# A change to a kernel

A Trainium2 kernel in raw Bass. Each change is traced through the code before it is run; then its result is given, and at the end why.

## The inputs

From the reference program:

~~~python
kernel_name = 'mk_macaron_d1_jaxref_r8_d6a8ef'
~~~

The reference program's inputs, by name, type and shape:

~~~text
L0_attn_x: float32 [8, 512, 128]
L0_attn_w_qkv: float32 [128, 384]
L0_attn_w_out: float32 [128, 128]
L0_attn_b_out: float32 [128]
L0_attn_gamma: float32 [128]
L0_attn_beta: float32 [128]
L0_ffn_ln_gamma: float32 [128]
L0_ffn_ln_beta: float32 [128]
L0_ffn_fc1_q: int32 [128, 512]
L0_ffn_fc1_scales: float32 [1, 512]
L0_ffn_fc1_bias: float32 [512]
L0_ffn_fc2_q: int32 [512, 128]
L0_ffn_fc2_scales: float32 [4, 128]
L0_ffn_fc2_bias: float32 [128]
~~~

## The kernel

This version passes the check below. Parts that the changes do not touch are left out, as marked.

~~~python
from contextlib import ExitStack
import concourse.bass as bass
from concourse import mybir
F32 = mybir.dt.float32
F32R = mybir.dt.float32r
I32 = mybir.dt.int32
ACT = mybir.ActivationFunctionType
ALU = mybir.AluOpType
P = 128
B, S, D = 8, 512, 128
H, HD = 16, 8
F = 512
TT = S // P
FT = F // P
HG = 4
NG = H // HG
NP, PH = NG // 2, 2 * HG
STEPS = NG * TT
ROW = P // HG
SLOTS = ROW // HD
QK_SCALES = (HD ** -0.5, 1.0)
VW = P // HG
HW = VW // 2
QB = S // VW
LN_EPS = 1e-5
KERN_EPS = 1e-6
ZERO_POINT = 128.0
FIRST_FILLS = ["hT", "fc1.0", "fc1.1", "fc1.2", "fc1.3", "fc2", "uT", "v", "k", "q"]
PRE_FILLS = ["hT", "fc1.0", "fc1.1", "fc1.2", "fc1.3", "fc2", "uT", "k", "q", "v"]
BESIDE = ["load_x", "xr", "x1_beta", "u_bias"]
POST_FILLS = ["hT", "fc1.0", "fc1.1", "fc1.2", "fc1.3", "fc2"]
FIRST_PARTS = [("k0", 0), ("q0", 0), ("q0", 1), ("k0", 1)]
PE_FIRST = [
    "warm_up.8", "weights.b1", "first.hT.0", "first.fc1.0.0", "first.fc1.1.0", "first.hT.1", "first.low.0.0",
    "first.fc1.2.0", "first.fc1.3.0", "first.low.1.0", "first.low.2.0", "first.low.3.0",
    "first.fc1.0.1", "first.low.0.1", "first.fc1.1.1", "first.low.1.1", "first.fc1.2.1", "first.low.2.1",
    "first.fc1.3.1", "first.low.3.1", "first.fc2.0.0",
    "first.fc2.0.1", "first.fc2.1.0", "first.fc2.2.0", "first.fc2.3.0", "first.fc2.1.1", "first.fc2.2.1",
    "first.fc2.3.1", "warm_up.7", "first.uT.0", "first.k0.0", "first.uT.1", "first.q0.0", "first.q0.1", "first.v.0",
    "first.k0.1"
]
PE_START = [
    (["first.v.1", "first.k.1"], []),
    (["first.q.1"], ["pre.hT@1"]),
    ([], []),
    (["pre.fc1.0@1"], []),
    (["pre.fc1.1@1"], []),
    (["pre.fc1.2@1"], []),
    (["pre.fc1.3@1"], []),
    (["pre.fc2.0@1"], ["pre.fc2.1@1"]),
    (["pre.fc2.2@1", "pre.fc2.3@1"], []),
    ([], []),
    ([], []),
    ([], ["pre.uT@1"]),
    ([], ["pre.k@1"]),
    ([], ["pre.q@1"]),
    ([], ["pre.v@1"]),
    (["pre.hT@2"], []),
]
PE_ORDER = [
# ... lines 61 to 72 left out
    ([], ["pre.k@1", "post.fc1.1@-1"]),
    ([], ["pre.q@1", "post.fc1.2@-1"]),
    ([], ["pre.v@1"]),
    (["post.fc1.3@-1", "pre.hT@2"], []),
]
BARE_STEPS = (3, 4, 5, 6, 7, 8, 10)
PE_LAST = ([], [
    "post.fc2.0@-2", "post.fc2.1@-2", "post.fc2.2@-2", "last.op.0@-1", "last.op.1@-1", "post.fc2.3@-2", "warm_up.23@-1",
    "last.hT.0@-1", "last.fc1.0.0@-1", "last.fc1.1.0@-1", "last.fc1.2.0@-1", "last.hT.1@-1", "last.fc1.3.0@-1",
    "last.low.0.0@-1", "last.low.1.0@-1", "last.low.2.0@-1", "last.low.3.0@-1", "last.fc1.0.1@-1", "last.fc1.1.1@-1",
    "last.low.0.1@-1", "last.fc1.2.1@-1", "last.low.1.1@-1", "last.fc1.3.1@-1", "last.low.2.1@-1", "last.low.3.1@-1",
    "last.fc2.0.0@-1", "last.fc2.0.1@-1", "last.fc2.1.0@-1", "last.fc2.2.0@-1", "last.fc2.1.1@-1", "last.fc2.3.0@-1",
    "last.fc2.2.1@-1", "last.fc2.3.1@-1"
])
ACT_FIRST = [
    "weights.w1_hi", "first.hT.0", "first.hT.1", "first.fc1.0.1", "first.fc1.1.1",
    "first.fc1.2.1", "first.fc1.3.1", "first.uT.0", "first.t_u.0", "first.uT.1", "first.k0.0", "first.q0.0",
    "first.t_u.1", "first.q0.1", "first.v.0", "first.k0.1"
]
ACT_START = [
    ["first.v.1", "first.k.1"],
    ["first.q.1"],
    ["pre.hT@1", "pre.load_x@2"],
    ["pre.fc1.0@1"],
    ["pre.fc1.1@1"],
    ["pre.fc1.2@1"],
    ["pre.fc1.3@1"],
    [],
    [],
    [],
    [],
    ["pre.uT@1"],
    ["pre.k@1"],
    ["pre.q@1"],
# ... lines 107 to 109 left out
ACT_ORDER = [
# ... lines 111 to 127 left out
ACT_LAST = [
# ... lines 129 to 131 left out
DVE_FIRST = [
    "weights.slots", "first.x_stats.0", "first.x_stats.1", "weights.w1", "first.x_apply.0", "weights.w1_lo",
    "first.x_apply.1", "first.hT.0", "weights.b1", "first.hT.1", "weights.w2", "weights.w_qkv", "first.xr.1",
    "pre.x_stats@1", "first.x1.0", "first.x1_stats.0", "first.x1.1", "first.x1_stats.1", "first.u_apply.0",
    "first.u_apply.1", "first.uT.0", "first.uT.1", "first.k0.0", "first.q0.0", "first.q0.1", "first.k0.1"
]
DVE_START = [
    ["first.k_lo.1"],
    ["first.q_lo.1"],
    ["pre.hT@1"],
    [],
    ["pre.x_stats@2"],
    [],
    [],
    [],
    ["pre.x1@1"],
    ["pre.x1_stats@1"],
    [],
    [],
    ["oT.0", "den.0", "pre.k_lo@1"],
    ["pre.q_lo@1"],
    ["a.0"],
    ["pre.hT@2"],
]
DVE_ORDER = [
# ... lines 157 to 173 left out
DVE_LAST = [
# ... lines 175 to 179 left out
POOL_FIRST = [
# ... lines 181 to 183 left out
POOL_START = [
# ... lines 185 to 187 left out
POOL_ORDER = [
# ... lines 189 to 204 left out
]
POOL_LAST = [
    "last.y_stats.0@-1", "last.y_stats.1@-1", "last.x2_stats.0@-1", "last.x2_stats.1@-1", "last.mix@-1"
]
def heads_of(g):
    return slice(PH * (g // 2) + g % 2, PH * (g // 2 + 1), 2)
def tasks(b, names):
    for entry in names:
        name, _, offset = entry.partition("@")
        stage, _, what = name.partition(".")
        batch = b + int(offset or 0)
        if 0 <= batch < B and ((stage, batch) not in (("pre", 0), ("post", B - 1)) or what in BESIDE):
            yield stage, what, batch
def build(nc, x, w_qk, w_v, w_out, fc1_q, fc2_q, fc2_scales, columns, lines, out):
    x_rows = x.rearrange("b (p t) d -> b p t d", t=TT)
    out_rows = out.rearrange("b (p t) d -> b p t d", t=TT)
    with ExitStack() as ctx:
        def sb(name, shape, dtype=F32):
            return ctx.enter_context(nc.sbuf_tensor(name, shape, dtype))
        def psum(name, shape):
            return ctx.enter_context(nc.psum_tensor(name, shape, F32))
        def sem(name):
            return ctx.enter_context(nc.semaphore(name))
# ... lines 228 to 233 left out
        wqk_hi, wqk_lo = sb("wqk_hi", [P, 4, D], F32R), sb("wqk_lo", [P, 4, D], F32R)
# ... lines 235 to 257 left out
            def x(self, b):
                return self.two_x[b % len(self.two_x)]
            def n(self, fill):
                return self.fills.index(fill) + 1
            def n_at_edge(self, fill):
                return (FIRST_FILLS if self.fills is PRE_FILLS else self.fills).index(fill) + 1
# ... lines 264 to 277 left out
        pre, post = Stage("pre", PRE_FILLS, 2), Stage("post", POST_FILLS, 1)
        norm_x, norm_x1 = Norm("norm_x", True), Norm("norm_x1", False)
        norm_y, norm_x2 = Norm("norm_y", False), Norm("norm_x2", True)
        def cols_of(h):
            return slice(S // 2 * h, S // 2 * (h + 1))
        def tiles_of(h):
            return range(TT // 2 * h, TT // 2 * (h + 1))
        def rows_in(h):
            return slice(TT // 2 * h, TT // 2 * (h + 1))
        def half_bank(st, h):
            return ((pre, post) if st is pre else (post, pre))[h].bank
        def turn_bank(st, h):
            return half_bank(pre, h) if st is pre else (pre.bank, o_bank[0])[h]
        def of_half(first, whole, h, b):
            return (first, 1) if h == 0 else (whole, b + 1)
        def filled(st, h, fill):
            n = st.n_at_edge(fill)
            return (st.full_a, n) if h == 0 else (st.full, len(st.fills) * (0 if st is pre else B - 1) + n)
        def emptied(st, h, fill):
            if st is post and fill.startswith("fc1"):
                return last_silu, int(fill[-1]) + 1
            if st is post and h == 1:
                return last_free, ("hT", "fc2").index(fill) + 1
            if h == 1 or fill.startswith("fc1"):
                return st.free, len(st.fills) * (0 if st is pre else B - 1) + st.n_at_edge(fill)
            return st.free_a, st.n_at_edge(fill) - (FT if fill != "hT" else 0)
        def free_before(st, b, fill):
            return len(st.fills) * b + st.n(fill) - 1
        def first_bank(i, h):
            return scores[1][:, h, cols_of(h)] if i == 0 else (scores[0][:, 0, :], o_bank[0])[h][:, cols_of(h)]
        def first_high(i):
            return (post.t_hi, post.t_lo)[i]
        def copied(g, b):
            return 64 * (b + 1 if g > 0 else b)
# ... lines 312 to 314 left out
        qk_parts = [sb("q_parts", [P, 2, S], F32R), sb("k_parts", [P, 2, S], F32R)]
# ... lines 316 to 318 left out
        probs = sb("probs", [P, 2, HG, S])
# ... lines 320 to 326 left out
        scores = [psum(f"scores{i}", [P, 2, S]) for i in range(2)]
# ... lines 328 to 334 left out
        w1_ready, w2_ready, wqkv_ready = sem("w1_ready"), sem("w2_ready"), sem("wqkv_ready")
        ident_ready, ident_zero, warm_ready, v_ready = sem("ident_ready"), sem("ident_zero"), sem("warm_ready"), sem("v_ready")
        x_loaded = [sem(f"x_loaded{i}") for i in range(2)]
        high_in = [sem("q_high_in"), sem("k_high_in")]
        qk_in = [sem(f"qk_in{g}") for g in range(NG)]
        slots_link, slots_ready = sem("slots_link"), sem("slots_ready")
        first_made, first_high_in, first_in = sem("first_made"), sem("first_high_in"), sem("first_in")
        v_in, v_in_a = sem("v_in"), sem("v_in_first_half")
        u_rows, u_rows_by_t, u_hi_in, u_lo_in = (sem("u_rows"), sem("u_rows_by_t"), sem("u_hi_in"),
                                                  sem("u_lo_in"))
        last_silu, last_free = sem("last_silu"), sem("last_bank_free_second_half")
        u_hi_a, u_lo_a, x_loaded_a = sem("u_hi_first_half"), sem("u_lo_first_half"), sem("x_loaded_first_half")
        op_a, y_a, y_link_a, x2_a = (sem("op_first_half"), sem("y_first_half"), sem("y_link_first_half"),
                                     sem("x2_first_half"))
        scores_done = [sem(f"scores_done{i}") for i in range(2)]
        probs_done = [sem(f"probs_done{i}") for i in range(2)]
        pv_done = sem("pv_done")
        o_read, a_done, aT_in = sem("o_read"), sem("a_done"), sem("aT_in")
        op_done, y_done = sem("op_done"), sem("y_done")
        norm_link = sem("norm_link")
        x1_beta_in, u_bias_in = sem("x1_beta_in"), sem("u_bias_in")
        y_link, yn_in, yg_in, x2_done = sem("y_link"), sem("yn_in"), sem("yg_in"), sem("x2_done")
        out_stored = sem("out_stored")
        block = ctx.enter_context(nc.Block())
        def rows_to(op, g, first):
            return op[first::2, g, :].bitcast(F32)
        def rows_of(i, parts, g):
            return qk_parts[i][ROW * g:ROW * (g + 1), parts, :].bitcast(F32)
# ... lines 363 to 398 left out
        def _(pe):
            mm, transpose = nc.tensor.matmul, nc.tensor.transpose
            def next_fill(st, b, fill):
                if free_before(st, b, fill) > 0:
                    pe.wait_ge(st.free, free_before(st, b, fill))
            def warm_up(n):
                for _ in range(n):
                    mm(o_bank[1][:, 0:P], ident[:, :], ident[:, :], start=True, stop=True)
            def keep_warm(n):
                pe.wait_ge(pre.free, len(PRE_FILLS) * B)
                for _ in range(n):
                    mm(pre.bank[:, 0:P], ident[:, :], ident[:, :], start=True, stop=True)
            def transposes(st, b, rows, done):
                pe.wait_ge(done, b + 1)
                for t in range(TT):
                    last = transpose(st.bank[:, P * t:P * (t + 1)], rows[:, t, :], ident[:, :])
                last.then_inc(st.full, 1)
            def by_tokens(into, tokens, t, w, start, stop):
                for j in range(HG):
                    part = slice(P * t + VW * j, P * t + VW * (j + 1))
                    last = mm(into[VW * j:VW * (j + 1), P * t:P * (t + 1)], tokens[:, part], w, start=start, stop=stop)
                return last
            def two_products(into, w_hi, w_lo, t_hi):
                mm(into, w_hi, t_hi, start=True, stop=False)
                mm(into, w_lo, t_hi, start=False, stop=False)
            def ffn(st, b, what):
# ... lines 425 to 438 left out
                elif what.startswith("fc2"):
                    f = int(what[-1])
                    if f == 0:
                        next_fill(st, b, "fc2")
                    pe.wait_ge(st.free, len(st.fills) * b + st.n(f"fc1.{f}"))
                    for t in range(TT):
                        last = by_tokens(st.bank, st.y[:, f, :], t, w2[:, f, :], f == 0 and t == 0, f == FT - 1 and t == TT - 1)
                    if f == FT - 1:
                        last.then_inc(st.full, 1)
            def step_scores(b, s):
                g, kt = divmod(s, TT)
# ... lines 450 to 452 left out
                    pe.wait_ge(first_in, 4)
                if kt == 0 and copied(g, b) > 0:
                    pe.wait_ge(qk_in[g], copied(g, b))
                for j in range(2):
                    for i in range(2):
                        if STEPS * b + s > 0:
                            pe.wait_ge(probs_done[i], 2 * STEPS * b + 2 * s - 1 + j)
                        rows = slice(ROW * (2 * i + j), ROW * (2 * i + j + 1))
                        mm(scores[i][:, j, :], k_op[rows, g, P * kt:P * (kt + 1)], q_op[rows, g, :],
                           start=True, stop=True).then_inc(scores_done[i], 1)
            def step_values(b, s):
                g, kt = divmod(s, TT)
                pair, odd = divmod(g, 2)
# ... lines 466 to 471 left out
                        pe.wait_ge(first_in, 4)
                    if g == 2 and b == 0:
                        pe.wait_ge(*emptied(pre, 1, "k"))
                    if not odd and NP * b + pair - 1 > 0:
                        pe.wait_ge(o_read, NP * b + pair - 1)
                for i in range(2):
                    pe.wait_ge(probs_done[i], 2 * STEPS * b + 2 * s + 2)
                for j in range(HG):
                    last = mm(o_bank[pair][VW * j:VW * (j + 1), :], v_op[:, kt, heads_of(g).start + 2 * j, :],
                              probs[:, s % 2, j, :], start=(odd == 0 and kt == 0), stop=(odd == 1 and kt == TT - 1))
                last.then_inc(pv_done, 1)
            def task(stage, what, b):
                if stage == "pre":
# ... lines 485 to 488 left out
                    elif what in ("q", "k"):
# ... lines 490 to 493 left out
                        pe.wait_ge(u_lo_in, b + 1)
                        mm(pre.bank[:, :], wqk_hi[:, i, :], pre.t_lo[:, :], start=False, stop=True).then_inc(pre.full, 1)
                    elif what == "v":
                        pe.wait_ge(pre.free, per * b + pre.n("uT"))
                        next_fill(pre, b, "v")
                        for t in range(TT):
# ... lines 500 to 515 left out
            def edge(st, b, what, h):
                cols, into = cols_of(h), half_bank(st, h)
                done = st.full if h else st.full_a
                if what in ("hT", "uT"):
# ... lines 520 to 524 left out
                    for t in tiles_of(h):
# ... lines 526 to 529 left out
                        last = transpose(turn_bank(st, h)[:, P * t:P * (t + 1)], rows[:, t, :], ident[:, :])
                    last.then_inc(done, 1)
                elif what.startswith("fc1"):
                    f = int(what[-1])
                    weights, to = slice(P * f, P * (f + 1)), scores[f // 2][:, f % 2, cols]
                    pe.wait_ge(*of_half(st.t_hi_a, st.t_hi_in, h, b))
                    if st is pre:
                        pe.wait_ge(w1_ready, 1)
                    else:
                        for i in range(2):
                            pe.wait_ge(probs_done[i], 2 * STEPS * B)
                    two_products(to, w1_hi[:, weights], w1_lo[:, weights], st.t_hi[:, cols])
                elif what.startswith("low"):
                    f = int(what[-1])
                    weights, to = slice(P * f, P * (f + 1)), scores[f // 2][:, f % 2, cols]
                    pe.wait_ge(*emptied(st, h, "hT"))
                    mm(to, w1_hi[:, weights], st.t_lo[:, cols], start=False, stop=True).then_inc(done, 1)
                elif what.startswith("fc2"):
                    f = int(what[-1])
# ... lines 549 to 551 left out
                    if st is post and f == 0 and h == 0:
                        pe.wait_ge(post.free, len(post.fills) * b)
                    elif st is post and f == 0:
                        pe.wait_ge(*emptied(post, 0, "hT"))
# ... lines 556 to 558 left out
                    if f == FT - 1:
                        last.then_inc(done, 1)
                elif what in ("q0", "k0"):
                    i = "qk".index(what[0])
                    pe.wait_ge(wqkv_ready, 1)
                    pe.wait_ge(*emptied(pre, 1, "fc1.3"))
                    pe.wait_ge(b1_ready, 1)
                    pe.wait_ge(*of_half(u_hi_a, u_hi_in, h, b))
                    two_products(first_bank(i, h), wqk_hi[:, 2 + i, :], wqk_lo[:, 2 + i, :], pre.t_hi[:, cols])
                    pe.wait_ge(*of_half(u_lo_a, u_lo_in, h, b))
                    mm(first_bank(i, h), wqk_hi[:, 2 + i, :], pre.t_lo[:, cols], start=False, stop=True).then_inc(first_made, 1)
                elif what in ("q", "k"):
                    i = "qk".index(what)
                    to = all_heads[i][:, :]
                    if what == "q":
                        pe.wait_ge(*emptied(pre, 1, "v"))
                    two_products(to, wqk_hi[:, i, :], wqk_lo[:, i, :], pre.t_hi[:, :])
                    mm(to, wqk_hi[:, i, :], pre.t_lo[:, :], start=False, stop=True).then_inc(done, 1)
                elif what == "v":
                    pe.wait_ge(wv_loaded, 16)
                    pe.wait_ge(*emptied(pre, h, "uT"))
                    for t in tiles_of(h):
                        last = by_tokens(into, t_u, t, wv[:, :], True, True)
                    last.then_inc(done, 1)
                elif what == "op":
                    pe.wait_ge(wo_loaded, 16)
                    pe.wait_ge(aT_in, b + 1)
                    if h == 0:
                        pe.wait_ge(pre.free, len(PRE_FILLS) * B)
                    for t in tiles_of(h):
                        last = by_tokens((pre.bank, o_bank[0])[h], aT, t, wo[:, :], True, True)
                    last.then_inc(op_done if h else op_a, 1)
            def bias_of_beta():
                pe.wait_ge(cols_loaded, 16)
                pe.wait_ge(w_link, 1)
                for f in range(FT):
                    last = mm(o_bank[0][:, f:f + 1], w1[:, P * f:P * (f + 1)], be_col, start=True, stop=True)
                last.then_inc(b1_added, 1)
            def work(b, names):
                for stage, what, tb in tasks(b, names):
                    if stage == "warm_up":
                        warm_up(int(what))
                    elif what == "b1":
                        bias_of_beta()
                    elif stage in ("first", "last"):
                        edge(pre if stage == "first" else post, tb, what[:-2], int(what[-1]))
                    else:
                        task(stage, what, tb)
# ... lines 607 to 624 left out
        def _(act):
            activation = nc.scalar.activation
            act.dma_start(pre.x(0)[:, rows_in(0), :], x_rows[0][:, rows_in(0), :]).then_inc(x_loaded_a, 16)
            act.dma_start(col_consts[:, :], columns.rearrange("(p n) -> p n", p=P)).then_inc(cols_loaded, 16)
            act.dma_start(rows4[:, :, :], lines.unsqueeze(0).to_broadcast([P, 4, D])).then_inc(rows_loaded, 16)
            def ffn(st, b, what):
                per = len(st.fills)
                if what == "hT":
                    act.wait_ge(st.full, per * b + st.n("hT"))
                    activation(st.t_hi[:, :], st.bank[:, :], ACT.Copy).then_inc(st.t_hi_in, 1)
                elif what.startswith("fc1"):
                    f = int(what[-1])
                    act.wait_ge(st.full, per * b + st.n(what))
                    activation(st.y[:, f, :], st.bank[:, :], ACT.Silu, bias=b1_sum[:, f:f + 1],
                               scale=s1_col[:, f:f + 1]).then_inc(st.free, 1)
            def task(stage, what, b):
                if stage == "pre":
                    per = len(PRE_FILLS)
                    if what == "uT":
                        act.wait_ge(pre.full, per * b + pre.n("uT"))
                        activation(pre.t_hi[:, :], pre.bank[:, :], ACT.Copy).then_inc(u_hi_in, 1)
                        activation(t_u[:, :], pre.bank[:, :], ACT.Copy).then_inc(pre.free, 1)
                    elif what in ("q", "k"):
                        i = "qk".index(what)
                        if what == "k" and b > 0:
                            for g in range(NG):
                                if copied(g, b - 1) > 0:
                                    act.wait_ge(qk_in[g], copied(g, b - 1))
                        act.wait_ge(pre.full, per * b + pre.n(what))
                        activation(qk_parts[i][:, 0, :], pre.bank[:, :], ACT.Copy, scale=QK_SCALES[i]).then_inc(high_in[i], 1)
                    elif what == "v":
                        if b > 0:
# ... lines 657 to 679 left out
            def edge(st, b, what, h):
# ... lines 681 to 685 left out
                elif what.startswith("fc1"):
# ... lines 687 to 690 left out
                    activation(st.y[:, f, :], scores[f // 2][:, f % 2, :], ACT.Silu, bias=b1_sum[:, f:f + 1],
                               scale=s1_col[:, f:f + 1]).then_inc(done, 1)
                elif what == "uT":
                    act.wait_ge(*filled(pre, h, "uT"))
                    activation(pre.t_hi[:, cols], into[:, cols], ACT.Copy).then_inc(u_hi_in if h else u_hi_a, 1)
                elif what == "t_u":
                    act.wait_ge(*of_half(u_lo_a, u_lo_in, h, b))
                    activation(t_u[:, cols], into[:, cols], ACT.Copy).then_inc(done, 1)
                elif what in ("q0", "k0"):
                    i = "qk".index(what[0])
                    act.wait_ge(slots_ready, 2)
                    act.wait_ge(first_made, FIRST_PARTS.index((what, h)) + 1)
                    activation(first_high(i)[:, cols], first_bank(i, h), ACT.Copy, scale=sign_slot[:, i:i + 1]
                               ).then_inc(first_high_in, 1)
                elif what in ("q", "k"):
                    i = "qk".index(what)
                    act.wait_ge(*filled(pre, 1, what))
                    activation(qk_parts[i][:, 0, :], all_heads[i][:, :], ACT.Copy, scale=QK_SCALES[i]).then_inc(high_in[i], 1)
                elif what == "v":
                    act.wait_ge(*filled(pre, h, "v"))
                    activation(v_rows[:, rows_in(h), :], into[:, cols].rearrange("p (t d) -> p t d", d=D), ACT.Copy
                               ).then_inc(done, 1)
                elif what == "store":
                    act.wait_ge(*emptied(post, h, "fc2"))
                    act.dma_start(out_rows[b][:, rows_in(h), :], o_rows[:, rows_in(h), :]).then_inc(out_stored, 16)
            def prepare_w1_hi():
                act.wait_ge(w_link, 1)
                act.wait_ge(cols_loaded, 16)
                activation(w1_hi[:, :], w1[:, :], ACT.Copy, scale=g_col).then_inc(w_link, 1)
            def work(b, names):
                for stage, what, tb in tasks(b, names):
                    if stage == "weights":
                        prepare_w1_hi()
                    elif stage in ("first", "last"):
                        edge(pre if stage == "first" else post, tb, what[:-2], int(what[-1]))
                    else:
                        task(stage, what, tb)
            act.wait_ge(warm_ready, 1)
            activation(warm[:, 1:2], warm[:, 0:1], ACT.Silu)
            work(0, ACT_FIRST)
            for b in range(B):
                for s, beside in enumerate(ACT_ORDER if b > 0 else ACT_START):
                    if STEPS * b + s - 1 > 0:
                        act.wait_ge(pv_done, STEPS * b + s - 1)
                    for j in range(2):
                        act.wait_ge(scores_done[0], 2 * STEPS * b + 2 * s + j + 1)
                        activation(probs[:, s % 2, j, :], scores[0][:, j, :], ACT.Relu).then_inc(probs_done[0], 1)
                    work(b, beside)
            work(B, ACT_LAST)
            act.wait_ge(out_stored, 16 * (B + 1))
        @block.vector
        def _(dve):
            v = nc.vector
            def prepare_slots():
                dve.wait_ge(ident_ready, 1)
                by_slot = ident[:, :].rearrange("p (r c) -> p r c", c=SLOTS)
                v.tensor_reduce(low_slot[:, 0:1], by_slot[:, :, 1::2], mybir.AxisListType.XY, ALU.add)
                v.tensor_reduce(low_slot[:, 1:2], by_slot[:, :, 2:4], mybir.AxisListType.XY, ALU.add).then_inc(slots_link, 1)
                dve.wait_ge(slots_link, 1)
                for i in range(2):
                    v.tensor_scalar(sign_slot[:, i:i + 1], low_slot[:, i:i + 1], 2.0 * QK_SCALES[i], -QK_SCALES[i],
                                    ALU.mult, ALU.add).then_inc(slots_ready, 1)
                dve.wait_ge(slots_ready, 2)
                v.tensor_scalar(low_slot[:, 0:1], low_slot[:, 0:1], QK_SCALES[0], None, ALU.mult
                                ).then_inc(slots_ready, 1)
            def prepare_w1():
                dve.wait_ge(w1_loaded, 16)
                v.tensor_scalar(w1[:, :], w1_int[:, :], -ZERO_POINT, None, ALU.add).then_inc(w_link, 1)
            def prepare_w1_lo():
                dve.wait_ge(w_link, 2)
                v.scalar_tensor_tensor(w1_lo[:, :], w1[:, :], g_col, w1_hi[:, :].bitcast(F32),
                                       ALU.mult, ALU.subtract).then_inc(w1_ready, 1)
            def prepare_b1():
                dve.wait_ge(b1_added, 1)
                dve.wait_ge(cols_loaded, 16)
                v.tensor_tensor(b1_sum[:, :], o_bank[0][:, 0:FT], s1_col, ALU.mult).then_inc(b1_link, 1)
                dve.wait_ge(b1_link, 1)
                v.tensor_tensor(b1_sum[:, :], b1_sum[:, :], b1_col, ALU.add).then_inc(b1_ready, 1)
            def prepare_w2():
                dve.wait_ge(w2_loaded, 32)
                v.tensor_scalar(w2[:, :, :], w2_int[:, :, :], 0.25, -0.25 * ZERO_POINT, ALU.mult, ALU.add).then_inc(w2_link, 1)
                dve.wait_ge(w2_link, 1)
                v.tensor_tensor(w2[:, :, :], w2[:, :, :], s2_rows[:, :, :], ALU.mult).then_inc(w2_ready, 1)
            def prepare_qkv():
                dve.wait_ge(wqkv_loaded, 16)
                v.tensor_copy(wqk_hi[:, :, :], wqk[:, :, :]).then_inc(wqk_link, 1)
                dve.wait_ge(wqk_link, 1)
                v.tensor_tensor(wqk_lo[:, :, :], wqk[:, :, :], wqk_hi[:, :, :].bitcast(F32), ALU.subtract
                                ).then_inc(wqkv_ready, 1)
            def row_stats(norm, b, rows):
                for t in range(TT):
                    last = v.bn_stats(norm.stats[:, t, :], rows[:, t, :])
                last.then_inc(norm.counted, 1)
                dve.wait_ge(norm.counted, b + 1)
                if b > 0:
                    dve.wait_ge(norm.shift_in, b)
                    if norm.twice:
                        dve.wait_ge(norm.mix_in, 2 * b)
                for t in range(TT):
                    last = v.bn_aggr(norm.mv[:, t, :], norm.stats[:, t, :])
                last.then_inc(norm.measured, 1)
            def low_t(st, hi_in, count, done):
                dve.wait_ge(hi_in, count)
                v.tensor_tensor(st.t_lo[:, :], st.bank[:, :], st.t_hi[:, :].bitcast(F32), ALU.subtract
                                ).then_inc(done, 1)
# ... lines 796 to 871 left out
            def half_stats(norm, b, rows, h):
                for t in tiles_of(h):
                    last = v.bn_stats(norm.stats[:, t, :], rows[:, t, :])
                last.then_inc(norm.counted if h else norm.counted_a, 1)
                dve.wait_ge(*of_half(norm.counted_a, norm.counted, h, b))
                if b > 0:
                    dve.wait_ge(norm.shift_in, b)
                    if norm.twice:
                        dve.wait_ge(norm.mix_in, 2 * b)
                for t in tiles_of(h):
                    last = v.bn_aggr(norm.mv[:, t, :], norm.stats[:, t, :])
                last.then_inc(norm.measured if h else norm.measured_a, 1)
            def normalise(norm, b, dst, rows, i, done, by_t, h):
                dve.wait_ge(*of_half(norm.measured_a, norm.measured, h, b))
                dve.wait_ge(*of_half(norm.rs_a, norm.rs_in, h, b))
                for t in tiles_of(h):
                    v.tensor_scalar(dst[:, t, :], rows[:, t, :], norm.mv[:, t, 0:1], norm.rs[:, i, t:t + 1],
                                    ALU.subtract, ALU.mult).then_inc(by_t if t < TT - 1 else done, 1)
            def edge(st, b, what, h):
# ... lines 891 to 919 left out
                elif what == "x1":
                    dve.wait_ge(*filled(pre, h, "fc2"))
                    dve.wait_ge(pre.res, b + 1)
                    v.tensor_tensor(x1[:, ts, :], into[:, cols].rearrange("p (t d) -> p t d", d=D), pre.xr[:, ts, :], ALU.add
                                    ).then_inc(done, 1)
                elif what == "x1_stats":
                    dve.wait_ge(*emptied(pre, h, "fc2"))
# ... lines 927 to 933 left out
                elif what in ("q0", "k0"):
                    i = "qk".index(what[0])
                    dve.wait_ge(slots_ready, 3)
                    dve.wait_ge(first_high_in, FIRST_PARTS.index((what, h)) + 1)
                    v.scalar_tensor_tensor((q_op, k_op)[i][:, 0, cols], first_bank(i, h), low_slot[:, i:i + 1],
                                           first_high(i)[:, cols].bitcast(F32), ALU.mult, ALU.subtract).then_inc(first_in, 1)
                elif what in ("q_lo", "k_lo"):
                    i = "qk".index(what[0])
                    dve.wait_ge(high_in[i], 1)
                    v.scalar_tensor_tensor(qk_parts[i][:, 1, :], all_heads[i][:, :], QK_SCALES[i],
                                           qk_parts[i][:, 0, :].bitcast(F32), ALU.mult, ALU.subtract).then_inc(done, 1)
                elif what == "y":
                    dve.wait_ge(*of_half(op_a, op_done, h, b))
                    dve.wait_ge(u_bias_in, b + 1)
                    v.tensor_tensor(y_rows[:, ts, :], (pre.bank, o_bank[0])[h][:, cols].rearrange("p (t d) -> p t d", d=D),
                                    u1_bias[:, b % 2, ts, :], ALU.add).then_inc(y_done if h else y_a, 1)
                elif what == "y_stats":
# ... lines 951 to 974 left out
                elif what == "out":
# ... lines 976 to 978 left out
                    v.tensor_tensor(o_rows[:, ts, :], into[:, cols].rearrange("p (t d) -> p t d", d=D), post.xr[:, ts, :],
                                    ALU.add).then_inc(done, 1)
            def work(b, names):
                prepare = {"slots": prepare_slots, "w1": prepare_w1, "w1_lo": prepare_w1_lo, "b1": prepare_b1, "w2": prepare_w2,
                           "w_qkv": prepare_qkv}
                for stage, what, tb in tasks(b, names):
                    if stage == "weights":
                        prepare[what]()
                    elif stage in ("first", "last"):
                        edge(pre if stage == "first" else post, tb, what[:-2], int(what[-1]))
                    else:
                        task(stage, what, tb)
            work(0, DVE_FIRST)
            for b in range(B):
                for s, beside in enumerate(DVE_ORDER if b > 0 else DVE_START):
                    if STEPS * b + s - 1 > 0:
                        dve.wait_ge(pv_done, STEPS * b + s - 1)
                    for j in range(2):
                        dve.wait_ge(scores_done[1], 2 * STEPS * b + 2 * s + j + 1)
                        v.tensor_scalar(probs[:, s % 2, 2 + j, :], scores[1][:, j, :], 0.0, None, ALU.max
                                        ).then_inc(probs_done[1], 1)
                    work(b, beside)
            work(B, DVE_LAST)
        @block.gpsimd
        def _(pool):
            p = nc.gpsimd
            p.memset(warm[:, :], 0.0).then_inc(warm_ready, 1)
# ... lines 1006 to 1014 left out
            def prepare_b2():
                pool.wait_ge(rows_loaded, 16)
                p.tensor_scalar(b2_quarter[:, :], b2_rows, 0.25, 0.0, ALU.mult, ALU.add).then_inc(b2_ready, 1)
            def deviations(norm, b):
                i = 1 if norm.twice else 0
# ... lines 1020 to 1046 left out
            def normalise(norm, b, dst, rows, i):
                pool.wait_ge(norm.shift_in, b + 1)
                for t in range(TT):
                    last = p.tensor_scalar(dst[:, t, :], rows[:, t, :], norm.rs[:, i, t:t + 1],
                                           norm.shift[:, i, t:t + 1], ALU.mult, ALU.add)
                return last
            def mix(norm, b):
                pool.wait_ge(norm.mean_in, b + 1)
                p.tensor_scalar(norm.var[:, 0, :], norm.mv[:, :, 1], 1.0, LN_EPS, ALU.mult, ALU.add).then_inc(norm.half_in, 1)
                pool.wait_ge(norm.half_in, 3 * b + 1)
                p.tensor_tensor(norm.rs[:, 0, :], norm.var[:, 0, :], minus_half[:, 0, :], ALU.pow).then_inc(norm.half_in, 1)
                pool.wait_ge(norm.half_in, 3 * b + 2)
                p.tensor_tensor(norm.shift[:, 0, :], norm.minus_mean[:, :], norm.rs[:, 0, :], ALU.mult
                                ).then_inc(norm.half_in, 1)
                p.tensor_scalar(norm.mix[:, 0, :], norm.rs[:, 0, :], 0.5, 1.0, ALU.mult, ALU.add).then_inc(norm.mix_in, 1)
                pool.wait_ge(norm.half_in, 3 * (b + 1))
                p.tensor_scalar(norm.mix[:, 1, :], norm.shift[:, 0, :], 0.5, 0.0, ALU.mult, ALU.add).then_inc(norm.mix_in, 1)
# ... lines 1064 to 1080 left out
            def values(g, ts):
                heads, first = heads_of(g), HW * (g % 2)
                rows = v_rows[:, ts, :].rearrange("p t (h d) -> p t h d", d=HD)[:, :, heads, :]
                by_one = v_op[:, ts, heads, first + HD:first + HD + 1].to_broadcast([P, ts.stop - ts.start, HG, HD])
                return p.tensor_tensor(v_op[:, ts, heads, first:first + HD], rows, by_one, ALU.mult)
            def first_values(h):
                pool.wait_ge(v_ready, 3)
                pool.wait_ge(*emptied(pre, h, "v"))
                values(0, rows_in(h)).then_inc(v_in if h else v_in_a, 1)
# ... lines 1090 to 1156 left out
            def work(b, names):
                for stage, what, tb in tasks(b, names):
                    if (stage, what) == ("last", "mix"):
                        mix(norm_x2, tb)
                    elif what.startswith("v_in"):
                        first_values(int(what[-1]))
                    elif stage in ("first", "last"):
                        norm = {"x_stats": norm_x, "x1_stats": norm_x1, "y_stats": norm_y, "x2_stats": norm_x2}[what[:-2]]
                        half_deviations(norm, tb, int(what[-1]))
                    else:
                        task(stage, what, tb)
# ... lines 1168 to 1173 left out
_INS = ['L0_ffn_fc1_q', 'L0_ffn_fc2_q', 'L0_ffn_fc2_scales']
_COLUMNS = ['L0_ffn_fc1_scales', 'L0_ffn_fc1_bias', 'L0_ffn_ln_gamma', 'L0_ffn_ln_beta']
_LINES = ['L0_ffn_fc2_bias', 'L0_attn_gamma', 'L0_attn_beta', 'L0_attn_b_out']
def kernel(**inputs):
# ... lines 1178 to 1183 left out
    def given(name, a):
        arrays[f"in_{name}_dram"] = a
        args.append(nc.dram_tensor(f"in_{name}_dram", a.shape, _mybir.dt.from_np(a.dtype), kind="ExternalInput").ap())
# ... lines 1187 to 1199 left out
    out = nc.dram_tensor("out_0_dram", (B, S, D), F32, kind="ExternalOutput").ap()
# ... lines 1201 to 1204 left out
~~~

## The check

Each version is built for the chip and then run in the instruction-level simulator with its race detector on. The run must end, and the outputs must be finite and agree with the reference within bounds. A version can fail by a data race, a semaphore race, a deadlock, NaN or inf, wrong values, a read of memory that it has not written, or a refusal by the build. The simulator fills memory that was never written with NaN and refuses most reads of bytes that still belong to an earlier tile.

## Change 1, to the kernel above

~~~diff
--- before.py
+++ after.py
@@ -25,30 +25,30 @@
 LN_EPS = 1e-5
 KERN_EPS = 1e-6
 ZERO_POINT = 128.0
-FIRST_FILLS = ["hT", "fc1.0", "fc1.1", "fc1.2", "fc1.3", "fc2", "uT", "v", "k", "q"]
+FIRST_FILLS = ["hT", "fc1.0", "fc1.1", "fc1.2", "fc1.3", "fc2", "uT", "v.0", "v.1", "k"]
 PRE_FILLS = ["hT", "fc1.0", "fc1.1", "fc1.2", "fc1.3", "fc2", "uT", "k", "q", "v"]
 BESIDE = ["load_x", "xr", "x1_beta", "u_bias"]
 POST_FILLS = ["hT", "fc1.0", "fc1.1", "fc1.2", "fc1.3", "fc2"]
 FIRST_PARTS = [("k0", 0), ("q0", 0), ("q0", 1), ("k0", 1)]
 PE_FIRST = [
-    "warm_up.8", "weights.b1", "first.hT.0", "first.fc1.0.0", "first.fc1.1.0", "first.hT.1", "first.low.0.0",
-    "first.fc1.2.0", "first.fc1.3.0", "first.low.1.0", "first.low.2.0", "first.low.3.0",
-    "first.fc1.0.1", "first.low.0.1", "first.fc1.1.1", "first.low.1.1", "first.fc1.2.1", "first.low.2.1",
-    "first.fc1.3.1", "first.low.3.1", "first.fc2.0.0",
-    "first.fc2.0.1", "first.fc2.1.0", "first.fc2.2.0", "first.fc2.3.0", "first.fc2.1.1", "first.fc2.2.1",
-    "first.fc2.3.1", "warm_up.7", "first.uT.0", "first.k0.0", "first.uT.1", "first.q0.0", "first.q0.1", "first.v.0",
-    "first.k0.1"
+    "warm_up.11", "first.hT.0", "weights.b1", "first.hT.1", "first.fc1.0.0", "first.low.0.0", "first.fc1.1.0",
+    "first.low.1.0", "first.fc1.0.1", "first.low.0.1", "first.fc1.2.0", "first.low.2.0", "first.fc1.1.1",
+    "first.low.1.1", "first.fc1.2.1", "first.low.2.1", "first.fc1.3.0", "first.low.3.0", "first.fc1.3.1",
+    "first.low.3.1", "first.fc2.0.0", "first.fc2.0.1", "first.fc2.1.0", "first.fc2.2.0", "first.fc2.3.0",
+    "first.fc2.1.1", "first.fc2.2.1", "first.fc2.3.1", "warm_up.8", "first.uT.0", "first.k0.0", "first.uT.1",
+    "first.k0_low.0", "first.q0.0", "first.q0_low.0", "first.q0.1", "first.q0_low.1", "first.v.0", "first.k0.1",
+    "first.k0_low.1"
 ]
 PE_START = [
-    (["first.v.1", "first.k.1"], []),
-    (["first.q.1"], ["pre.hT@1"]),
+    (["first.v.1", "first.k.1"], ["pre.hT@1"]),
+    (["first.q.1"], ["pre.fc1.0@1"]),
+    ([], ["pre.fc1.1@1"]),
+    ([], ["pre.fc1.2@1"]),
+    ([], ["pre.fc1.3@1"]),
+    ([], ["pre.fc2.0@1"]),
+    (["pre.fc2.1@1", "pre.fc2.2@1"], ["pre.fc2.3@1"]),
     ([], []),
-    (["pre.fc1.0@1"], []),
-    (["pre.fc1.1@1"], []),
-    (["pre.fc1.2@1"], []),
-    (["pre.fc1.3@1"], []),
-    (["pre.fc2.0@1"], ["pre.fc2.1@1"]),
-    (["pre.fc2.2@1", "pre.fc2.3@1"], []),
+    ([], []),
     ([], []),
     ([], []),
     ([], ["pre.uT@1"]),
@@ -76,6 +76,7 @@
     (["post.fc1.3@-1", "pre.hT@2"], []),
 ]
 BARE_STEPS = (3, 4, 5, 6, 7, 8, 10)
+THREE_BY_ACT = (0, 1, 2, 5, 6, 14)
 PE_LAST = ([], [
     "post.fc2.0@-2", "post.fc2.1@-2", "post.fc2.2@-2", "last.op.0@-1", "last.op.1@-1", "post.fc2.3@-2", "warm_up.23@-1",
     "last.hT.0@-1", "last.fc1.0.0@-1", "last.fc1.1.0@-1", "last.fc1.2.0@-1", "last.hT.1@-1", "last.fc1.3.0@-1",
@@ -90,13 +91,13 @@
     "first.t_u.1", "first.q0.1", "first.v.0", "first.k0.1"
 ]
 ACT_START = [
-    ["first.v.1", "first.k.1"],
-    ["first.q.1"],
-    ["pre.hT@1", "pre.load_x@2"],
-    ["pre.fc1.0@1"],
-    ["pre.fc1.1@1"],
+    ["first.v.1", "first.k.1", "pre.hT@1"],
+    ["first.q.1", "pre.fc1.0@1"],
+    ["pre.fc1.1@1", "pre.load_x@2"],
     ["pre.fc1.2@1"],
     ["pre.fc1.3@1"],
+    [],
+    [],
     [],
     [],
     [],
@@ -137,15 +138,15 @@
 ]
 DVE_START = [
     ["first.k_lo.1"],
-    ["first.q_lo.1"],
-    ["pre.hT@1"],
+    ["pre.hT@1", "first.q_lo.1"],
+    [],
     [],
     ["pre.x_stats@2"],
-    [],
     [],
     [],
     ["pre.x1@1"],
     ["pre.x1_stats@1"],
+    [],
     [],
     [],
     ["oT.0", "den.0", "pre.k_lo@1"],
@@ -208,6 +209,10 @@
 ]
 def heads_of(g):
     return slice(PH * (g // 2) + g % 2, PH * (g // 2 + 1), 2)
+def by_act(b, s):
+    return [(0, 0), (0, 1), (1, 1)] if b == B - 1 and s in THREE_BY_ACT else [(0, 0), (0, 1)]
+def by_dve(b, s):
+    return [bank for bank in ((1, 0), (1, 1)) if bank not in by_act(b, s)]
 def tasks(b, names):
     for entry in names:
         name, _, offset = entry.partition("@")
@@ -291,9 +296,17 @@
         def of_half(first, whole, h, b):
             return (first, 1) if h == 0 else (whole, b + 1)
         def filled(st, h, fill):
+            if fill == "v":
+                return pre.full, pre.n_at_edge(f"v.{h}")
+            if fill == "q":
+                return q_made, 1
             n = st.n_at_edge(fill)
             return (st.full_a, n) if h == 0 else (st.full, len(st.fills) * (0 if st is pre else B - 1) + n)
         def emptied(st, h, fill):
+            if fill == "v":
+                return pre.free, pre.n_at_edge(f"v.{h}")
+            if fill == "q":
+                return q_taken, 1
             if st is post and fill.startswith("fc1"):
                 return last_silu, int(fill[-1]) + 1
             if st is post and h == 1:
@@ -338,6 +351,7 @@
         high_in = [sem("q_high_in"), sem("k_high_in")]
         qk_in = [sem(f"qk_in{g}") for g in range(NG)]
         slots_link, slots_ready = sem("slots_link"), sem("slots_ready")
+        q_made, q_taken = sem("first_q_made"), sem("first_q_taken")
         first_made, first_high_in, first_in = sem("first_made"), sem("first_high_in"), sem("first_in")
         v_in, v_in_a = sem("v_in"), sem("v_in_first_half")
         u_rows, u_rows_by_t, u_hi_in, u_lo_in = (sem("u_rows"), sem("u_rows_by_t"), sem("u_hi_in"),
@@ -347,7 +361,7 @@
         op_a, y_a, y_link_a, x2_a = (sem("op_first_half"), sem("y_first_half"), sem("y_link_first_half"),
                                      sem("x2_first_half"))
         scores_done = [sem(f"scores_done{i}") for i in range(2)]
-        probs_done = [sem(f"probs_done{i}") for i in range(2)]
+        probs_done = [[sem(f"probs_done{i}_{j}") for j in range(2)] for i in range(2)]
         pv_done = sem("pv_done")
         o_read, a_done, aT_in = sem("o_read"), sem("a_done"), sem("aT_in")
         op_done, y_done = sem("op_done"), sem("y_done")
@@ -456,7 +470,7 @@
                 for j in range(2):
                     for i in range(2):
                         if STEPS * b + s > 0:
-                            pe.wait_ge(probs_done[i], 2 * STEPS * b + 2 * s - 1 + j)
+                            pe.wait_ge(probs_done[i][j], STEPS * b + s)
                         rows = slice(ROW * (2 * i + j), ROW * (2 * i + j + 1))
                         mm(scores[i][:, j, :], k_op[rows, g, P * kt:P * (kt + 1)], q_op[rows, g, :],
                            start=True, stop=True).then_inc(scores_done[i], 1)
@@ -475,7 +489,8 @@
                     if not odd and NP * b + pair - 1 > 0:
                         pe.wait_ge(o_read, NP * b + pair - 1)
                 for i in range(2):
-                    pe.wait_ge(probs_done[i], 2 * STEPS * b + 2 * s + 2)
+                    for j in range(2):
+                        pe.wait_ge(probs_done[i][j], STEPS * b + s + 1)
                 for j in range(HG):
                     last = mm(o_bank[pair][VW * j:VW * (j + 1), :], v_op[:, kt, heads_of(g).start + 2 * j, :],
                               probs[:, s % 2, j, :], start=(odd == 0 and kt == 0), stop=(odd == 1 and kt == TT - 1))
@@ -537,7 +552,8 @@
                         pe.wait_ge(w1_ready, 1)
                     else:
                         for i in range(2):
-                            pe.wait_ge(probs_done[i], 2 * STEPS * B)
+                            for j in range(2):
+                                pe.wait_ge(probs_done[i][j], STEPS * B)
                     two_products(to, w1_hi[:, weights], w1_lo[:, weights], st.t_hi[:, cols])
                 elif what.startswith("low"):
                     f = int(what[-1])
@@ -565,6 +581,8 @@
                     pe.wait_ge(b1_ready, 1)
                     pe.wait_ge(*of_half(u_hi_a, u_hi_in, h, b))
                     two_products(first_bank(i, h), wqk_hi[:, 2 + i, :], wqk_lo[:, 2 + i, :], pre.t_hi[:, cols])
+                elif what in ("q0_low", "k0_low"):
+                    i = "qk".index(what[0])
                     pe.wait_ge(*of_half(u_lo_a, u_lo_in, h, b))
                     mm(first_bank(i, h), wqk_hi[:, 2 + i, :], pre.t_lo[:, cols], start=False, stop=True).then_inc(first_made, 1)
                 elif what in ("q", "k"):
@@ -573,13 +591,13 @@
                     if what == "q":
                         pe.wait_ge(*emptied(pre, 1, "v"))
                     two_products(to, wqk_hi[:, i, :], wqk_lo[:, i, :], pre.t_hi[:, :])
-                    mm(to, wqk_hi[:, i, :], pre.t_lo[:, :], start=False, stop=True).then_inc(done, 1)
+                    mm(to, wqk_hi[:, i, :], pre.t_lo[:, :], start=False, stop=True).then_inc(q_made if what == "q" else done, 1)
                 elif what == "v":
                     pe.wait_ge(wv_loaded, 16)
                     pe.wait_ge(*emptied(pre, h, "uT"))
                     for t in tiles_of(h):
                         last = by_tokens(into, t_u, t, wv[:, :], True, True)
-                    last.then_inc(done, 1)
+                    last.then_inc(pre.full, 1)
                 elif what == "op":
                     pe.wait_ge(wo_loaded, 16)
                     pe.wait_ge(aT_in, b + 1)
@@ -709,7 +727,7 @@
                 elif what == "v":
                     act.wait_ge(*filled(pre, h, "v"))
                     activation(v_rows[:, rows_in(h), :], into[:, cols].rearrange("p (t d) -> p t d", d=D), ACT.Copy
-                               ).then_inc(done, 1)
+                               ).then_inc(pre.free, 1)
                 elif what == "store":
                     act.wait_ge(*emptied(post, h, "fc2"))
                     act.dma_start(out_rows[b][:, rows_in(h), :], o_rows[:, rows_in(h), :]).then_inc(out_stored, 16)
@@ -732,9 +750,9 @@
                 for s, beside in enumerate(ACT_ORDER if b > 0 else ACT_START):
                     if STEPS * b + s - 1 > 0:
                         act.wait_ge(pv_done, STEPS * b + s - 1)
-                    for j in range(2):
-                        act.wait_ge(scores_done[0], 2 * STEPS * b + 2 * s + j + 1)
-                        activation(probs[:, s % 2, j, :], scores[0][:, j, :], ACT.Relu).then_inc(probs_done[0], 1)
+                    for i, j in by_act(b, s):
+                        act.wait_ge(scores_done[i], 2 * STEPS * b + 2 * s + j + 1)
+                        activation(probs[:, s % 2, 2 * i + j, :], scores[i][:, j, :], ACT.Relu).then_inc(probs_done[i][j], 1)
                     work(b, beside)
             work(B, ACT_LAST)
             act.wait_ge(out_stored, 16 * (B + 1))
@@ -941,7 +959,8 @@
                     i = "qk".index(what[0])
                     dve.wait_ge(high_in[i], 1)
                     v.scalar_tensor_tensor(qk_parts[i][:, 1, :], all_heads[i][:, :], QK_SCALES[i],
-                                           qk_parts[i][:, 0, :].bitcast(F32), ALU.mult, ALU.subtract).then_inc(done, 1)
+                                           qk_parts[i][:, 0, :].bitcast(F32), ALU.mult, ALU.subtract
+                                           ).then_inc(q_taken if what == "q_lo" else done, 1)
                 elif what == "y":
                     dve.wait_ge(*of_half(op_a, op_done, h, b))
                     dve.wait_ge(u_bias_in, b + 1)
@@ -993,10 +1012,10 @@
                 for s, beside in enumerate(DVE_ORDER if b > 0 else DVE_START):
                     if STEPS * b + s - 1 > 0:
                         dve.wait_ge(pv_done, STEPS * b + s - 1)
-                    for j in range(2):
-                        dve.wait_ge(scores_done[1], 2 * STEPS * b + 2 * s + j + 1)
-                        v.tensor_scalar(probs[:, s % 2, 2 + j, :], scores[1][:, j, :], 0.0, None, ALU.max
-                                        ).then_inc(probs_done[1], 1)
+                    for i, j in by_dve(b, s):
+                        dve.wait_ge(scores_done[i], 2 * STEPS * b + 2 * s + j + 1)
+                        v.tensor_scalar(probs[:, s % 2, 2 * i + j, :], scores[i][:, j, :], 0.0, None, ALU.max
+                                        ).then_inc(probs_done[i][j], 1)
                     work(b, beside)
             work(B, DVE_LAST)
         @block.gpsimd
~~~

### Trace

1. The hunks, in order.
 - `FIRST_FILLS`: drops "v", "q", adds "v.0", "v.1"; still ten entries.
 - `PE_FIRST`: reorders the edge work, and adds `k0_low`/`q0_low` entries.
 - `PE_START`: `pre.hT@1` moves from step 1's second list to step 0's; the fc1/fc2 work of batch 1 moves earlier.
 - `THREE_BY_ACT`, `by_act`, `by_dve`: in batch 7, at six steps, ACT takes score bank (1,1) from DVE.
 - `ACT_START`: `pre.hT@1` goes into step 0, `pre.fc1.0@1` into step 1 after `first.q.1`.
 - `DVE_START`: step 1 becomes `pre.hT@1`, then `first.q_lo.1`.
 - `filled`/`emptied`: special cases for "v" and "q"; new semaphores `q_made`, `q_taken`.
 - `probs_done`: becomes a 2x2 table with new wait counts on PE.
 - `q0`/`k0` on PE: split into high and low products.
 - Edge v, q, q_lo: increment `pre.full`, `pre.free`, `q_made`, `q_taken` instead of `done`.

2. Does the ten-entry count still fit? On `pre.full`, the second halves of hT, four low products, fc2 and uT give 7. v.0 makes 8, v.1 makes 9, k makes 10, and q goes to `q_made`. `filled` asks 8 for v.0, 9 for v.1, 10 for k, 1 for q. All come from PE, in the order v.0, v.1, k. These agree.

3. On `pre.free`, t_u.1 gives 7, ACT's v.0 gives 8, v.1 gives 9, DVE's k_lo gives 10. k_lo follows `dve.wait_ge(high_in[i], 1)`, which ACT raises in `first.k.1`, after `first.v.1` on its FIFO queue. The tenth increment therefore cannot overtake the ninth. Pool's `emptied(pre, h, "v")` sees 8 and 9. The half semaphore `free_a` loses its v increment, but its printed reader through "v" has moved away too.

4. `probs_done[i][j]`: each cell gets one increment per step. `pe.wait_ge(probs_done[i][j], STEPS * b + s)` before scores of step s asks for s earlier steps; at b=0, s=1 it is 1, and at b=7, s=15 it is 127. Values ask `STEPS * b + s + 1`, and the last stage asks 128. A cell may change owner between ACT and DVE in batch 7. Is its increment order then certain? The next score matmul into that bank waits for the previous count, and the next owner waits for that matmul through `scores_done`, so increments to one cell are serial.

5. `by_act` in batch 7: at s=0 the list is (0,0), (0,1), (1,1); DVE keeps (1,0). The destination `2 * i + j` gives slots 0, 1, 3 and 2, so all four are written once. ACT waits `scores_done[1]` at 2*STEPS*b + 2s + 2, the count reached by the j=1 matmul on bank 1. Both engines wait `pv_done` before rewriting `probs[:, s % 2]`. No conflict arises here.

6. Split low products: `first.k0.0`, then `first.uT.1`, then `first.k0_low.0`. Both k0 products target `first_bank(1, 0)`, which is `scores[0][:, 0, 0:256]`; uT.1 goes to `turn_bank(pre, 1)`, which is post.bank. No opening matmul into the k0 bank comes between. q0's halves are followed at once by their low parts. The `first_made` order k0.0, q0.0, q0.1, k0.1 equals `FIRST_PARTS`. This split holds.

7. Now the moved `pre.hT@1`. PE_START runs a pair of lists per step; the loop itself is left out. The order between a step's second list and the next step's first list is constrained by printed lines: step 14's second list is `pre.v@1` and step 15's first list is `pre.hT@2`. The hT fill must wait for all twenty earlier frees through `next_fill`, among them v's, so the second list of a step precedes the first list of the next. The new fc2 split agrees: fc2.0, which opens the accumulation with `f == 0 and t == 0`, is in step 5's second list, and fc2.1 in step 6's first.

8. Hence the new PE order is v.1, k.1 (step 0, first), `pre.hT@1` (step 0, second), then `first.q.1` (step 1, first). Formerly q.1 was in step 1's first list and hT@1 in its second, so q.1 preceded hT@1.

9. What does `first.q.1` read? `two_products(to, wqk_hi[:, i, :], wqk_lo[:, i, :], pre.t_hi[:, :])` and then `mm(to, wqk_hi[:, i, :], pre.t_lo[:, :], ...)`. These must hold batch 0's u in high and low parts, the high part written by ACT's edge uT into `pre.t_hi[:, cols]`.

10. What does hT@1 write? On ACT: `act.wait_ge(st.full, per * b + st.n("hT"))`, that is 10 + 1 = 11, then `activation(st.t_hi[:, :], st.bank[:, :], ACT.Copy)` with st = pre. That is the same `pre.t_hi`, used without any batch index. On DVE, `low_t` writes `st.t_lo[:, :]`, the companion tensor; the call for hT is in lines left out, but the function is the printed low-part helper.

11. Is ACT's write held until q.1 has read? `pre.full` reaches 11 when PE's hT@1 transposes complete. Those wait only `pre.free` >= 10, which is now k_lo, because q no longer counts in `pre.free`, if the left-out hT lines call `next_fill` for batch 1. Before the change, the count 10 was q_lo, and q.1 preceded hT@1 on PE, so the increment that released ACT covered q's reads. ACT's step 0 list is v.1, k.1, hT@1, with no wait on `q_made` before hT; `first.q.1` stands only in step 1.

12. Could PE's q.1 be ordered otherwise? Its only waits are `emptied(pre, 1, "v")`, `pre.free` >= 9, raised by ACT's v.1 copy ahead of its hT@1, and in the step around it the scores of step 1, whose waits need `probs_done` of step 0. ACT makes those before its hT@1, so they do not order q.1 after the copy either. PE program order places hT@1's transposes before q.1, so the increment that releases ACT comes before q.1's reads. ACT's copy over 512 columns and PE's matmuls on the same bytes are unordered. The Trainium skill's architecture overview says engines run in parallel and are ordered only by semaphores, and that unsynchronised access to one memory is a hazard.

13. Would a different interleaving in the omitted loop rescue it? If scores run one step ahead, `probs_done` of step 1 could order ACT's copy before q.1, but q would then read batch 1's transposed data. DVE's step 1 places its hT work after its step 1 relu and before q_lo, again with no wait on `q_made`, so the write to `pre.t_lo` against q.1's low product stays open. Putting q.1 before hT@1 would need the list order that step 7 excludes.

14. Deadlock check: ACT's hT@1 needs PE's hT@1, which on `pre.free` needs at most DVE's k_lo, which needs ACT's earlier k. DVE's hT@1 needs ACT's step 0 copy only. q_lo needs `high_in[0]` from ACT's q.1, which needs PE's `q_made`. No cycle shows, so the run reaches the conflict.

15. Weighing: semaphore counts, relu hand-over and low-product split all close. The fault is the lost q dependency: batch 1's hT copy into `pre.t_hi` (and the low part into `pre.t_lo`) against PE's batch 0 q projection. On hardware wrong q heads may follow, but the detector should meet the unordered write and read first. The forecast is a data race in SBUF, early in batch 0.

Verdict before the run: it fails with a data race (chance of passing: 6 in 100).

### Result

The version failed with a data race.

~~~text
RaceCondition: Single-core race (core 0)
WRITE(pre_t_hi) without proper synchronization with prior op READ(pre_t_hi) which is PE instruction #164, but this WRITE is only synchronized with PE instructions through #158.
Prior Instruction I-478 :  PE Matmult out=[dt.float32@post_bank_set:[[512, 128], [1, 512]]] in=[dt.float32r@pre_t_hi_set:[[512, 128], [1, 512]], dt.float32r@wqk_lo_set:[[512, 128], [1, 128]]] start_tensor_calc=False stop_tensor_calc=False tile_size=(128, 128) tile_position=(0, 0) 
Current Instruction I-4518 : ACT Activation wait:S[pre_bank_full]>=11 out=[dt.float32r@pre_t_hi_set:[[512, 128], [1, 512]]] in=[dt.float32@pre_bank_set:[[512, 128], [1, 512]], 0, 1, 0] func=ActivationFunctionType.Copy  update:S[pre_t_hi_in]++1
~~~

## Trying a fix

Step 12 found this: ACT's `pre.hT@1` write waits for `pre_bank_full` >= 11, covering PE through #158, while `first.q.1` reads `pre_t_hi` at #164. ACT must first observe `q_made`; placing hT@1 after ACT's `first.q.1` supplies that without an added wait.

~~~diff
--- before.py
+++ after.py
@@ -92,6 +92,6 @@
 ]
 ACT_START = [
-    ["first.v.1", "first.k.1", "pre.hT@1"],
-    ["first.q.1", "pre.fc1.0@1"],
+    ["first.v.1", "first.k.1"],
+    ["first.q.1", "pre.hT@1", "pre.fc1.0@1"],
     ["pre.fc1.1@1", "pre.load_x@2"],
     ["pre.fc1.2@1"],
~~~

ACT's q copy waits for `q_made`, raised by the last q product, so the following hT copy is ordered after every read of `pre.t_hi` and `pre.t_lo`. DVE's low part waits for that copy and inherits the order. Counts stay unchanged, and PE likely needs hT only at `pre.fc1.0@1`, after q.1, so no cycle appears. A second race hidden in the split q counts or left-out lines is the main risk. Chance of passing: 85 in 100.

The patched version passed the check.

The run confirms that ACT's copy after `first.q.1` closes the race with no deadlock; the patched version was not run on a chip. It cures the fault. The check met no race on `pre.t_lo` either; the reason given for that rests on left-out lines, since the `low_t` call is assumed to wait for ACT's copy. What is given up is the copy's place in step 0: it now also follows ACT's step 1 relus and its copy of q.

## Why change 1 failed

The rule, from the Trainium skill's architecture overview, is that engines are ordered only by semaphores. Before the change, PE ran `first.q.1` ahead of `pre.hT@1`, so the eleventh count on `pre.full`, which ACT's hT copy waits for, came after q's reads; the change put hT@1 first and took q off `pre.full`. A chip is exposed too: q could read batch 1's data (not run).

The trace in hindsight. Steps 8 to 12 decided it: step 8 named the lost order, q.1 ahead of hT@1 on PE, and step 11 that ACT has no wait on `q_made` before hT.

Step 11's "Those wait only `pre.free` >= 10" is false: for batch 1 the left-out hT lines wait for `emptied(pre, 0, "v")`, now `pre.free` >= 8, and `transposes` also has `pe.wait_ge(done, b + 1)`, which does not concern q. Step 12's "ACT makes those before its hT@1" is false for half of them: at b = 0 DVE raises the two `probs_done[1][j]` counts. Step 14's "DVE's hT@1 needs ACT's step 0 copy only" is false too: in DVE's queue it also follows the step 1 relus, which wait for PE through `scores_done[1]`. That adds no cycle.

The loop that walks the lists is left out; steps 7 and 8 inferred its order from the printed entries, and the message's instruction numbers support it. Step 13 rested on left-out task and step code. The `pre.t_lo` exposure it named is not in the message; in the patched version `q_made` comes after q's `pre.t_lo` product and ACT observes it before the hT copy, so `low_t` is ordered as well if the left-out call passes `t_hi_in`.

To carry over. When a fill is taken off a counting semaphore and given its own, list every later access that the old count held back, including rewrites of the operand buffers the fill reads, and find what now orders each one after the accesses it conflicts with.
